# A change to a kernel

A Trainium2 kernel in raw Bass. Each change is traced through the code before it is run; then its result is given, and at the end why.

## The inputs

From the reference program:

~~~python
kernel_name = 'mk_vit_tower_d4_tok_img256_r4_88068c'
~~~

The reference program's inputs, by name, type and shape:

~~~text
x: float32 [128, 64, 64, 1]
L0_tok_p_w: float32 [32, 3]
L0_tok_p_b: float32 [32]
L0_tok_fw: float32 [4, 2, 32, 32, 12, 12, 2]
L0_tok_w1_w: float32 [4, 32, 32]
L0_tok_w1_b: float32 [4, 32]
L0_tok_w2_w: float32 [4, 32, 32]
L0_tok_w2_b: float32 [4, 32]
L0_tok_q1_w: float32 [4, 32]
L0_tok_q1_b: float32 [4]
L0_tok_q2_w: float32 [1, 4]
L0_tok_q2_b: float32 [1]
L0_attn_q_weight: float32 [64, 64]
L0_ffn_gate_w: float32 [64, 8]
L0_ffn_gate_b: float32 [8]
L0_ffn_w1: float32 [8, 64, 256]
L0_ffn_b1: float32 [8, 256]
L0_ffn_w2: float32 [8, 256, 64]
L0_ffn_b2: float32 [8, 64]
L1_attn_wqv_w: float32 [1536, 64]
L1_attn_wqv_b: float32 [1536]
L1_attn_wk: float32 [8, 64]
L1_attn_fanin_w: float32 [64, 64]
L1_attn_fanin_b: float32 [64]
L1_ffn_router_w: float32 [8, 64]
L1_ffn_w1: float32 [8, 64, 64]
L1_ffn_b1: float32 [8, 64]
L1_ffn_w2: float32 [8, 64, 64]
L1_ffn_b2: float32 [8, 64]
L2_attn_Wqkv: float32 [192, 64]
L2_attn_ln1_g: float32 [64]
L2_attn_ln1_b: float32 [64]
L2_attn_W1: float32 [64, 64]
L2_attn_b1: float32 [64]
L2_attn_W2: float32 [64, 64]
L2_attn_b2: float32 [64]
L2_attn_ln2_g: float32 [64]
L2_attn_ln2_b: float32 [64]
L2_ffn_Wr: float32 [64, 8]
L2_ffn_br: float32 [8]
L2_ffn_W1: float32 [8, 64, 128]
L2_ffn_b1: float32 [8, 128]
L2_ffn_W2: float32 [8, 128, 64]
L2_ffn_b2: float32 [8, 64]
L2_ffn_gamma: float32 [64]
L2_ffn_beta: float32 [64]
L3_attn_w_norm1: float32 [64]
L3_attn_w_qkv: float32 [64, 192]
L3_attn_w_out: float32 [64, 64]
L3_attn_b_out: float32 [64]
L3_attn_w_norm2: float32 [64]
L3_ffn_W_gat: float32 [64, 16]
L3_ffn_att_src: float32 [4, 4]
L3_ffn_att_dst: float32 [4, 4]
L3_ffn_b_gat: float32 [16]
L3_ffn_ln_gamma: float32 [16]
L3_ffn_ln_beta: float32 [16]
L3_ffn_W1: float32 [4, 64, 128]
L3_ffn_b1: float32 [4, 128]
L3_ffn_W2: float32 [4, 128, 64]
L3_ffn_b2: float32 [4, 64]
L3_ffn_edge_index: int32 [2, 262144]
~~~

## The kernel

This version passes the check below. Parts that the changes do not touch are left out, as marked.

~~~python
import numpy as np
from contextlib import ExitStack, contextmanager
import concourse.bass as bass
from concourse import mybir
F32 = mybir.dt.float32
I32 = mybir.dt.int32
BF16 = mybir.dt.bfloat16
ALU = mybir.AluOpType
ACT = mybir.ActivationFunctionType
AX = mybir.AxisListType.X
P = 128
NB = 128
S = 64
D = 64
TILES = NB * S // P
IT = 16
STEPS = TILES // IT
GT = 4
G = IT // GT
class Tower:
    def __init__(self, nc, ctx):
        self.nc = nc
        self.ctx = ctx
        self.bank = [ctx.enter_context(nc.psum_tensor(f"bank{i}", [P, 512], F32)) for i in range(8)]
# ... lines 25 to 29 left out
        self.ident, self.ones, self.upto, self.before, self.iota = c["ident"], c["ones"], c["upto"], c["before"], c["iota"]
# ... lines 31 to 33 left out
    def sb(self, name, shape, dt=F32, ctx=None):
        n = self.built[name] = self.built.get(name, 0) + 1
        return (ctx or self.ctx).enter_context(self.nc.sbuf_tensor(name if n == 1 else f"{name}_{n}", list(shape), dt))
# ... lines 37 to 41 left out
    def stage(self, *names):
        nc = self.nc
        sems = [self.sem(n) for n in names]
        with nc.Block() as block:
            yield (block, *sems)
        nc.all_engine_barrier()
        for n, s in zip(names, sems):
            if n.startswith("pool_"):
                nc.gpsimd.dma_reset(range(s.num, s.num + 1))
            nc.gpsimd.sem_clear(s)
        nc.all_engine_barrier()
# ... lines 53 to 55 left out
    def link(self, ins):
        self.n += 1
        ins.then_inc(self.sem, 1)
        self.eng.wait_ge(self.sem, self.n)
# ... lines 60 to 62 left out
KX, KYG, KQ = 2 * M1, 3, 4
# ... lines 64 to 119 left out
def fno_layout(x, p_w, p_b, fw, w1_w, w1_b, w2_w, w2_b, q1_w, q1_b, q2_w, q2_b):
# ... lines 121 to 144 left out
    b1 = np.zeros((LAYERS, 4, 32, 8), f32)
# ... lines 146 to 161 left out
def fno_prelude(t, d, f):
# ... lines 163 to 166 left out
    with ExitStack() as ctx:
        sb = lambda name, shape: t.sb("fp_" + name, shape, ctx=ctx)
# ... lines 169 to 176 left out
        with t.stage("even_in", "odd_in", "small_in", "fold_done", "fold_turned", "s_done", "s_moved", "b_sum", "qb_done", "own", "even_kept", "odd_kept", "proj_kept", "proj_ready") as \
# ... lines 178 to 221 left out
            def _(v):
# ... lines 223 to 229 left out
                eye = const["eye32"][:].unsqueeze(1).broadcast_to([P, 4, 32])
# ... lines 231 to 248 left out
        sb = lambda name, shape: t.sb("f_" + name, shape, ctx=ctx)
# ... lines 250 to 260 left out
def fno(t, d, ranks):
# ... lines 262 to 268 left out
    with ExitStack() as ctx:
# ... lines 270 to 272 left out
        sb = lambda name, shape, dt=F32: t.sb("f_" + name, shape, dt, ctx=ctx)
# ... lines 274 to 277 left out
        stage = sb("stage", [P, KYG, KX, 2, CH])
# ... lines 279 to 296 left out
        with t.stage(*names) as (block, g_loaded, x0_done, x0_moved, x1_done, x1_moved, lift_done, lift_moved, q0_done, q0_moved,
# ... lines 298 to 391 left out
            def _(pe):
# ... lines 393 to 422 left out
                def mix(u, half):
                    gi, l = u // LAYERS, u % LAYERS
                    for k4 in range(KX // 4):
# ... lines 426 to 434 left out
                        for j in range(4):
                            kx = k4 * 4 + j
                            for r in range(2):
                                for kg in range(KYG):
                                    for q in range(2):
# ... lines 440 to 444 left out
                                        first = w[:, lo:lo + 2 * CH]
# ... lines 446 to 550 left out
            def _(act):
# ... lines 552 to 594 left out
                def spread(u, ch, cg):
                    act.wait_ge(used, yi(u, ch, cg) + 1)
                    n0 = channel(cg, 0)
                    dst = dd.rearrange("p b r k m -> p b (r k m)").rearrange("p b (f c) -> p b f c", c=CH)[:, :, :, n0:n0 + 4]
                    act.activation(dst, t.bank[6 + cg % 2][:, 0:384].rearrange("p (b f c) -> p b f c", b=4, c=4), ACT.Copy).then_inc(f_moved, 1)
# ... lines 600 to 612 left out
                def in_modes(u, ch):
                    for b in range(4):
# ... lines 615 to 617 left out
                        act.activation(dst, t.bank[6 + b % 2][:, 0:288].rearrange("p (k m b) -> p k m b", k=KYG, b=2), ACT.Copy).then_inc(e_moved, 1)
                def head(gi):
                    act.wait_ge(q_added, CHUNKS * LAYERS * (gi + 1))
                    for hf in range(2):
                        act.activation(qa[:, hf, :], qa[:, hf, :], ACT.Relu, bias=f.qb[:, 0:1]).then_inc(relu_done, 1)
                    for n in range(2):
                        act.wait_ge(o_done, 2 * gi + n + 1)
                        act.activation(hq[:, n * 8:(n + 1) * 8, :], t.bank[n][:, :].rearrange("p (k d) -> p k d", d=D), ACT.Identity, bias=const["q2_b_rep"][:, 0:1]).then_inc(o_moved, 1)
# ... lines 626 to 695 left out
def norm_stage(t, src, dst, eps, centre=True, gain=None, shift=None, add_src=False):
    nc, n = t.nc, src.shape[1]
    mean, var, tmp = t.n_mean[:, 0:n], t.n_var[:, 0:n], t.n_tmp[:, 0:n, :]
    with t.stage("own", "centred", "squared", "var_ready", "std_ready") as (block, own, centred, squared, var_ready, std_ready):
        base = dst if centre else src
        @block.vector
        def _(v):
            c = Chain(v, own)
            if centre:
                c.link(v.tensor_reduce(mean, src, AX, ALU.add))
                c.link(v.tensor_scalar(mean, mean, -1.0 / D, None, ALU.mult))
                v.tensor_tensor(dst, src, bc(mean, D), ALU.add).then_inc(centred, 1)
            v.wait_ge(squared, 1)
            c.link(v.tensor_reduce(var, tmp, AX, ALU.add))
            v.tensor_scalar(var, var, 1.0 / D, eps, ALU.mult, ALU.add).then_inc(var_ready, 1)
            v.wait_ge(std_ready, 1)
# ... lines 712 to 720 left out
        def _(act):
            if centre:
                act.wait_ge(centred, 1)
            act.activation(tmp, base, ACT.Square).then_inc(squared, 1)
            act.wait_ge(var_ready, 1)
            act.activation(var, var, ACT.Sqrt).then_inc(std_ready, 1)
def turn_stage(t, src, dst):
    nc = t.nc
    with t.stage("turned", "moved") as (block, turned, moved):
# ... lines 730 to 739 left out
        def _(act):
            for g in range(G):
                act.wait_ge(turned, g + 1)
                act.activation(dst[0:D, g * 512:(g + 1) * 512], t.bank[g % 2][0:D, :], ACT.Copy).then_inc(moved, 1)
def l0_attention(t, q_w):
    nc = t.nc
    with ExitStack() as ctx:
        x = t.sb("a0_x", [P, IT, D], ctx=ctx)
        xt = t.sb("a0_xt", [D + 1, IT * P], ctx=ctx)
# ... lines 749 to 754 left out
        with nc.Fori(0, STEPS) as it:
# ... lines 756 to 758 left out
            with t.stage("q_done", "q_moved", "s_done", "a_ready", "v_done", "h_added") as (block, q_done, q_moved, s_done, a_ready, v_done, h_added):
                @block.tensor
                def _(pe):
# ... lines 762 to 768 left out
                    for g in range(G):
                        if g >= 2:
                            pe.wait_ge(q_moved, g - 1)
                        pe.matmul(t.bank[g % 2][0:D, :], q_w, xt[0:D, g * 512:(g + 1) * 512], start=True, stop=True).then_inc(q_done, 1)
# ... lines 773 to 794 left out
                def _(v):
                    def add(g):
                        v.wait_ge(v_done, g + 1)
                        hg = t.h[:, bass.ds(it * IT + g * GT, GT), :]
                        v.tensor_tensor(hg, hg, t.bank[4 + g % 2][:, 0:GT * D].rearrange("p (k d) -> p k d", d=D), ALU.add).then_inc(h_added, 1)
# ... lines 800 to 817 left out
        self.k1, self.k2, self.one, self.tot = [t.sb(f"{name}_{k}", [P, n], ctx=ctx)[:] for k in ("k1", "k2", "one", "tot")]
        self.p1, self.p2, self.lg = [t.sb(f"{name}_{k}", [P, n, e], ctx=ctx)[:] for k in ("p1", "p2", "lg")]
class TopOneGate:
# ... lines 821 to 827 left out
    def vector(self, v, c, bank, l_done, gates):
        b, t = self.b, self.t
        v.wait_ge(l_done, TILES // GT)
        c.link(v.tensor_tensor(b.lg, bank[:, :].rearrange("p (k e) -> p k e", e=8), self.gb.unsqueeze(1).broadcast_to([P, TILES, 8]), ALU.add))
        c.link(v.tensor_reduce(b.k1, b.lg, AX, ALU.max))
        v.tensor_tensor(b.lg, b.lg, bc(b.k1, 8), ALU.subtract).then_inc(self.shifted, 1)
        v.wait_ge(self.exped, 1)
        c.link(v.tensor_reduce(b.tot, b.lg, AX, ALU.add))
        c.link(v.reciprocal(b.tot, b.tot))
        pick_first_of(c, v, t, b.lg, b.k1, b.p1, b.one, 8)
        v.tensor_copy(b.one, b.k1).then_inc(self.picked, 1)
        v.wait_ge(self.counted, 1)
        within = t.bank[3][:, :].rearrange("p (k e) -> p k e", e=8)
        total = t.bank[4][:, :].rearrange("p (k e) -> p k e", e=8)
        for e in range(8):
            last = v.tensor_tensor_scan(b.p2[:, :, e], total[:, :, e], b.p1[:, :, e], 0.0, ALU.add, ALU.bypass)
        c.link(last)
        c.link(v.tensor_tensor(b.p2, b.p2, total, ALU.subtract))
        c.link(v.tensor_tensor(b.p2, b.p2, within, ALU.add))
        c.link(v.tensor_scalar(b.p2, b.p2, self.cap, None, ALU.is_le))
        c.link(v.tensor_tensor(b.p2, b.p2, b.p1, ALU.mult))
        return v.tensor_tensor(gates, b.p2, bc(b.tot, 8), ALU.mult)
# ... lines 850 to 857 left out
class TopTwoGate:
# ... lines 859 to 864 left out
    def vector(self, v, c, bank, l_done, gates):
        b, t = self.b, self.t
        lg = bank[:, :].rearrange("p (k e) -> p k e", e=8)
        v.wait_ge(l_done, TILES // GT)
        c.link(v.tensor_reduce(b.k1, lg, AX, ALU.max))
        v.tensor_tensor(b.lg, lg, bc(b.k1, 8), ALU.subtract).then_inc(self.shifted, 1)
        v.wait_ge(self.exped, 1)
        c.link(v.tensor_reduce(b.tot, b.lg, AX, ALU.add))
        c.link(v.reciprocal(b.tot, b.tot))
        c.link(v.tensor_tensor(b.lg, b.lg, bc(b.tot, 8), ALU.mult))
        pick_first_of(c, v, t, b.lg, b.k1, b.p1, b.one, 8)
        c.link(v.scalar_tensor_tensor(gates, b.p1, -4.0, b.lg, ALU.mult, ALU.add))
        pick_first_of(c, v, t, gates, b.k2, b.p2, b.one, 8)
        c.link(v.tensor_tensor(b.tot, b.k1, b.k2, ALU.add))
        c.link(v.tensor_scalar(b.tot, b.tot, 1e-12, None, ALU.max))
        c.link(v.reciprocal(b.tot, b.tot))
        c.link(v.tensor_tensor(b.p1, b.p1, b.p2, ALU.add))
        c.link(v.tensor_tensor(b.p1, b.p1, b.lg, ALU.mult))
        return v.tensor_tensor(gates, b.p1, bc(b.tot, 8), ALU.mult)
# ... lines 884 to 888 left out
class ImageGate:
# ... lines 890 to 895 left out
        self.spread = t.sb("e2_spread", [P, TILES, 8], ctx=ctx)
# ... lines 897 to 907 left out
    def vector(self, v, c, bank, l_done, gates):
        b, t = self.b, self.t
        c.link(v.memset(self.mean[D:D + 1, :], 1.0))
        v.wait_ge(l_done, TILES // GT)
        v.tensor_scalar(self.mean[0:D, :], bank[0:D, 0:P], 1.0 / S, None, ALU.mult).then_inc(self.mean_ready, 1)
        v.wait_ge(self.logit_done, 1)
        self.softmax(v, c, t.bank[3][:, 0:8].unsqueeze(1), 1)
        v.tensor_tensor(self.rw[:], b.lg, bc(b.tot, 8), ALU.mult).then_inc(self.shares, 1)
        v.wait_ge(self.load_done, 1)
        load, over = b.p1[:, 0, :], b.p2[:, 0, :]
        c.link(v.tensor_scalar(load, t.bank[3][:, 0:8], float(S), None, ALU.mult))
        c.link(v.tensor_scalar(over, load, self.cap, None, ALU.is_gt))
        c.link(v.reciprocal(load, load))
        c.link(v.tensor_scalar(load, load, self.cap, -1.0, ALU.mult, ALU.add))
        c.link(v.tensor_scalar(load, load, 0.0, None, ALU.min))
        c.link(v.tensor_tensor(load, load, over, ALU.mult))
        c.link(v.tensor_scalar(load, load, 1.0, None, ALU.add))
        c.link(v.tensor_tensor(self.rw[:, 0, :], self.rw[:, 0, :], load, ALU.mult))
        self.softmax(v, c, self.rw[:], 2)
        c.link(v.tensor_tensor(b.lg, b.lg, bc(b.tot, 8), ALU.mult))
        pick_first_of(c, v, t, b.lg, b.k1, b.p1, b.one, 8)
        c.link(v.scalar_tensor_tensor(self.rw[:], b.p1, -4.0, b.lg, ALU.mult, ALU.add))
        pick_first_of(c, v, t, self.rw[:], b.k2, b.p2, b.one, 8)
        v.tensor_tensor(b.one, b.k2, b.k1, ALU.subtract).then_inc(self.apart, 1)
        v.wait_ge(self.exped, 3)
        c.link(v.tensor_scalar(b.tot, b.one, 1.0, None, ALU.add))
        c.link(v.reciprocal(b.tot, b.tot))
        c.link(v.tensor_tensor(b.p2, b.p2, bc(b.one, 8), ALU.mult))
        c.link(v.tensor_tensor(b.p1, b.p1, b.p2, ALU.add))
        c.link(v.tensor_tensor(b.p1, b.p1, bc(b.tot, 8), ALU.mult))
        v.tensor_tensor(self.spread[:], t.own_tile[:, :].unsqueeze(2).broadcast_to([P, TILES, 8]), b.p1.broadcast_to([P, TILES, 8]), ALU.mult).then_inc(self.spread_ready, 1)
        v.wait_ge(self.g_done, 1)
        return v.tensor_copy(gates, t.bank[4][:, :].rearrange("p (k e) -> p k e", e=8))
    def scalar(self, act):
# ... lines 942 to 945 left out
        act.activation(self.b.one, self.b.one, ACT.Exp).then_inc(self.exped, 1)
    def tensor(self, pe):
# ... lines 948 to 953 left out
        pe.matmul(t.bank[4][:, :], t.own_half[:, :], self.spread[:].rearrange("p k e -> p (k e)"), start=True, stop=True).then_inc(self.g_done, 1)
class ScoreGate:
    def __init__(self, t, ctx, scores):
        self.t, self.scores = t, scores
        self.b = GateBuffers(t, ctx, "e3", TILES, 4)
        self.apart, self.exped = [t.sem(n) for n in ("apart", "exped")]
    logits = None
    def vector(self, v, c, bank, l_done, gates):
        b, t = self.b, self.t
        pick_first_of(c, v, t, self.scores, b.k1, b.p1, b.one, 4)
        c.link(v.scalar_tensor_tensor(gates, b.p1, -1e30, self.scores, ALU.mult, ALU.add))
        pick_first_of(c, v, t, gates, b.k2, b.p2, b.one, 4)
        v.tensor_tensor(b.one, b.k2, b.k1, ALU.subtract).then_inc(self.apart, 1)
        v.wait_ge(self.exped, 1)
        c.link(v.tensor_scalar(b.tot, b.one, 1.0, None, ALU.add))
        c.link(v.reciprocal(b.tot, b.tot))
        c.link(v.tensor_tensor(b.p2, b.p2, bc(b.one, 4), ALU.mult))
        c.link(v.tensor_tensor(b.p1, b.p1, b.p2, ALU.add))
        return v.tensor_tensor(gates, b.p1, bc(b.tot, 4), ALU.mult)
    def scalar(self, act):
        act.wait_ge(self.apart, 1)
        act.activation(self.b.one, self.b.one, ACT.Exp).then_inc(self.exped, 1)
    def tensor(self, pe):
        pass
def experts(t, name, make_gate, E, F, act_fn, w1, b1, w2, b2, pick, base, finish, gain=None, shift=None, beside=None):
    nc = t.nc
# ... lines 980 to 985 stand in the diff
        x = sb("x", [P, IT, 2, D])
        sq = sb("sq", [P, IT, D])
        mean, var = sb("mean", [P, IT]), sb("var", [P, IT])
# ... lines 989 to 1003 stand in the diff
                def _(sp):
                    beside.fetch_all(sp, loaded)
                @block.gpsimd
                def _(p):
                    p.wait_ge(loaded, 32)
                    rounds = FIRST_SENDS // STEP_SENDS
                    for n in range(rounds):
                        if n < 2 * GS:
                            p.wait_ge(xt_moved, n // 2 + 1)
                        else:
                            p.wait_ge(y_done, (n - 2 * GS) * GS * units // (rounds - 2 * GS) + 1)
# ... lines 1015 to 1018 left out
            def _(pe):
                def turn_in(j):
                    pe.wait_ge(x_ready, j // 4 + 1)
                    if j >= 2:
                        pe.wait_ge(xt_moved, j - 1)
                    for k in range(GT):
                        last = pe.transpose(t.bank[j % 2][:, k * P:(k + 1) * P], x[:, j % 4 * GT + k].rearrange("p a d -> p (a d)"), t.ident[:, :])
                    last.then_inc(xt_turned, 1)
                def logits(j):
                    if gate.logits is None:
                        return
                    if base != "own":
                        pe.wait_ge(xt_moved, j + 1)
                    for k in range(j * GT, (j + 1) * GT):
# ... lines 1033 to 1068 stand in the diff
                        last = pe.matmul(o_bank[:, k * D:(k + 1) * D], yt[:, g % 2, k * P:(k + 1) * P], t.fold[:, :], start=True, stop=True)
                    last.then_inc(o_done, 1)
                for j in range(GS):
                    turn_in(j)
                    if base == "own":
                        logits(j)
                    elif j >= 1:
                        logits(j - 1)
                if base != "own":
# ... lines 1078 to 1101 stand in the diff
                def squares(i):
                    act.wait_ge(centred, i + 1)
                    act.activation(sq[:], x[:, :, 0, :], ACT.Square).then_inc(squared, 1)
                def root(i):
                    act.wait_ge(var_ready, i + 1)
                    act.activation(var[:], var[:], ACT.Sqrt).then_inc(std_ready, 1)
                def final_squares(i):
                    act.wait_ge(centred, CK + i + 1)
                    act.activation(sq[:], acc[:, i * IT:(i + 1) * IT, :], ACT.Square).then_inc(squared, 1)
                for i in range(CK):
                    squares(i)
                    root(i)
                    for j in range(4 * i, 4 * i + 4):
                        act.wait_ge(xt_turned, j + 1)
                        act.activation(xt[:, j * 512:(j + 1) * 512], t.bank[j % 2][:, :], ACT.Copy).then_inc(xt_moved, 1)
                gate.scalar(act)
                def turned_gates(g):
# ... lines 1119 to 1130 stand in the diff
                    if n == 2:
                        turned_gates(1)
                    if s == 2 and g >= 1:
                        move_out(g - 1)
                    if s == 3 and 1 <= g < GS - 1:
                        turned_gates(g + 1)
# ... lines 1137 to 1143 stand in the diff
                        root(CK + g // 4 - 1)
                move_out(GS - 1)
                if finish == "norm":
                    final_squares(CK - 1)
                    root(2 * CK - 1)
            @block.vector
            def _(v):
                c = Chain(v, own)
                def norm_in(i):
# ... lines 1153 to 1155 left out
                    if i >= 1:
                        v.wait_ge(xt_turned, 4 * i)
                        if base == "own":
                            v.wait_ge(l_done, 4 * i)
                    v.tensor_tensor(x[:, :, 0, :], hi, bc(mean[:], D), ALU.add).then_inc(centred, 1)
                    v.wait_ge(squared, i + 1)
                    c.link(v.tensor_reduce(var[:], sq[:], AX, ALU.add))
                    v.tensor_scalar(var[:], var[:], 1.0 / D, 1e-5, ALU.mult, ALU.add).then_inc(var_ready, 1)
                    v.wait_ge(std_ready, i + 1)
                    c.link(v.reciprocal(mean[:], var[:]))
                    v.tensor_tensor(x[:, :, 1, :], x[:, :, 0, :], bc(mean[:], D), ALU.mult)
                    c.link(v.tensor_tensor(x[:, :, 0, :], x[:, :, 0, :], bc(mean[:], D), ALU.mult))
                    v.sem_inc(x_ready, 1)
                    if base is not None:
                        c.link(v.tensor_copy(acc[:, i * IT:(i + 1) * IT, :], x[:, :, 0, :]))
                def gate_unit(n):
# ... lines 1172 to 1177 stand in the diff
                    v.wait_ge(o_done, g + 1)
                    if base is None:
                        c.link(v.tensor_copy(a, o))
                    else:
                        c.link(v.tensor_tensor(a, a, o, ALU.add))
                    v.sem_inc(o_used, 1)
# ... lines 1184 to 1197 left out
                def norm_out_a(i):
# ... lines 1199 to 1201 left out
                    v.tensor_tensor(ai, ai, bc(mean[:], D), ALU.add).then_inc(centred, 1)
                def norm_out_b(i):
                    v.wait_ge(squared, CK + i + 1)
                    c.link(v.tensor_reduce(var[:], sq[:], AX, ALU.add))
                    v.tensor_scalar(var[:], var[:], 1.0 / D, 1e-5, ALU.mult, ALU.add).then_inc(var_ready, 1)
                def norm_out_c(i):
                    hi, ai = t.h[:, i * IT:(i + 1) * IT, :], acc[:, i * IT:(i + 1) * IT, :]
                    v.wait_ge(std_ready, CK + i + 1)
                    c.link(v.reciprocal(mean[:], var[:]))
                    c.link(v.tensor_tensor(ai, ai, bc(mean[:], D), ALU.mult))
                    c.link(v.tensor_tensor(ai, ai, gain.unsqueeze(1).broadcast_to([P, IT, D]), ALU.mult))
                    c.link(v.tensor_tensor(ai, ai, shift.unsqueeze(1).broadcast_to([P, IT, D]), ALU.add))
# ... lines 1214 to 1227 stand in the diff
                        add_out(done)
                    if done is not None and finish == "guard":
                        guard_out(done)
                    if done is not None and finish == "norm":
                        norm_out_a(done)
                    if finish == "norm" and 4 <= g < GS and g % 4 == 1 and s == 2:
                        norm_out_b(g // 4 - 1)
                    if finish == "norm" and 4 <= g < GS and g % 4 == 1 and s == 4:
                        norm_out_c(g // 4 - 1)
                if finish == "norm":
                    norm_out_b(CK - 1)
                    norm_out_c(CK - 1)
def dense_stage(t, src_t, w, dst, width, base=None, K=D + 1):
    per = 512 // width if width > D else GT
    IT = dst.shape[1]
    with t.stage("m_done", "m_moved") as (block, m_done, m_moved):
# ... lines 1244 to 1261 left out
def linear_attention(t, xt, wq, wkv, qt, k, va, out):
    nc = t.nc
    with ExitStack() as ctx:
# ... lines 1265 to 1315 left out
        with t.stage("kv_done", "r_ready", "o_done", "o_used", "own") as (block, kv_done, r_ready, o_done, o_used, own):
            @block.tensor
            def _(pe):
                def outs(g):
                    pe.wait_ge(r_ready, g + 1)
                    if g >= 2:
                        pe.wait_ge(o_used, g - 1)
# ... lines 1323 to 1340 left out
            def _(v):
                c = Chain(v, own)
                mask = t.heads[:].unsqueeze(1).broadcast_to([D, GT, D])
                def divide(g):
# ... lines 1345 to 1349 left out
                    v.tensor_tensor(out[:, g * GT:(g + 1) * GT, :], o[:, :, 0:D], dn, ALU.mult).then_inc(o_used, 1)
# ... lines 1351 to 1363 left out
def act_dense_stage(t, xt, w, dst, func):
    with t.stage("m_done", "m_moved") as (block, m_done, m_moved):
        @block.tensor
        def _(pe):
            for g in range(G):
                if g >= 2:
                    pe.wait_ge(m_moved, g - 1)
                pe.matmul(t.bank[g % 2][0:D, :], w, xt[0:D + 1, g * 512:(g + 1) * 512], start=True, stop=True).then_inc(m_done, 1)
# ... lines 1372 to 1376 left out
def attention_buffers(t, ctx, name):
# ... lines 1378 to 1380 left out
    xt = t.sb(name + "_xt", [D + 1, IT * P], ctx=ctx)
# ... lines 1382 to 1390 left out
def l2_attention(t, wq, wkv, g1, b1, w1, w2, g2, b2):
    nc = t.nc
    with ExitStack() as ctx:
        x, y, z, xt, qt, va = attention_buffers(t, ctx, "a2")
# ... lines 1395 to 1411 left out
def l3_attention(t, n1, wq, wkv, wo, n2):
    nc = t.nc
    with ExitStack() as ctx:
        x, y, z, xt, qt, va = attention_buffers(t, ctx, "a3")
# ... lines 1416 to 1428 left out
def l1_attention(t, wq, wk, wvf, wvb, fan, fan_b, by_row):
# ... lines 1430 to 1432 left out
    with ExitStack() as ctx:
        sb = lambda name, shape: t.sb("a1_" + name, shape, ctx=ctx)
# ... lines 1435 to 1438 left out
        xt = sb("xt", [D + 1, 2, GP, P])
# ... lines 1440 to 1464 left out
        with t.stage(*names) as (block, own, centred, squared, var_ready, std_ready, x_ready, xt_turned, xt_moved,
# ... lines 1466 to 1468 left out
            def _(p):
# ... lines 1470 to 1472 left out
                for one in sent:
                    p.wait_ge(one, 16 * TILE_SENDS * TILES // SENDS)
            @block.vector
            def _(v):
                c = Chain(v, own)
                def centre(g):
# ... lines 1479 to 1481 left out
                    if g >= 1:
                        v.wait_ge(xt_turned, 2 * g)
                    v.tensor_tensor(x[:, :, 0, :], hg, bc(mean[:], D), ALU.add).then_inc(centred, 1)
                def variance(g):
                    v.wait_ge(squared, g + 1)
                    c.link(v.tensor_reduce(var[:], sq[:], AX, ALU.add))
                    v.tensor_scalar(var[:], var[:], 1.0 / D, 1e-5, ALU.mult, ALU.add).then_inc(var_ready, 1)
                def scaled(g):
                    hg = t.h[:, g * GP:(g + 1) * GP, :]
                    v.wait_ge(std_ready, g + 1)
                    c.link(v.reciprocal(mean[:], var[:]))
                    v.tensor_tensor(x[:, :, 1, :], x[:, :, 0, :], bc(mean[:], D), ALU.mult)
                    v.tensor_tensor(x[:, :, 0, :], x[:, :, 0, :], bc(mean[:], D), ALU.mult).then_inc(x_ready, 1)
                    v.wait_ge(x_ready, g + 1)
                    c.link(v.tensor_tensor(hg, hg, x[:, :, 0, :], ALU.add))
                    c.link(v.tensor_tensor(hg, hg, fan_b.unsqueeze(1).broadcast_to([P, GP, D]), ALU.add))
                def gated(g):
# ... lines 1499 to 1535 left out
            def _(act):
                def turned_in(g, j):
                    act.wait_ge(xt_turned, 2 * g + j + 1)
# ... lines 1539 to 1548 left out
                    last.then_inc(xt_moved, 1)
                def keys(k):
                    act.wait_ge(xt_moved, k // 4 + 1)
# ... lines 1552 to 1556 left out
                def squares(g):
                    act.wait_ge(centred, g + 1)
                    act.activation(sq[:], x[:, :, 0, :], ACT.Square).then_inc(squared, 1)
                def root(g):
                    act.wait_ge(var_ready, g + 1)
                    act.activation(var[:], var[:], ACT.Sqrt).then_inc(std_ready, 1)
# ... lines 1563 to 1565 left out
                def log(k):
                    act.wait_ge(den_done, k + 1)
                    act.activation(ln[:], den_b[:, :], ACT.Ln, bias=1.0).then_inc(ln_done, 1)
# ... lines 1569 to 1580 left out
                def backs(k):
                    act.wait_ge(vb_done, k + 1)
                    act.activation(vb[:, k % 2].rearrange("p m c w -> p (m c w)"), any_b[:, :], ACT.Copy).then_inc(vb_moved, 1)
# ... lines 1584 to 1591 left out
                def outs(k):
# ... lines 1593 to 1595 left out
                    act.activation(ot[:, k // GP % 2, k % GP, :], out_b[:, k % 2 * S:k % 2 * S + S], ACT.Copy).then_inc(o_moved, 1)
                def gate(g):
# ... lines 1598 to 1788 left out
def rank_items(n):
    first = (46, 22, 22, 22, 16)
# ... lines 1791 to 1802 left out
        sb = lambda name, shape, dt=F32: t.sb("r_" + name, shape, dt, ctx=ctx)
# ... lines 1804 to 1844 left out
        sb = lambda name, shape, dt=F32: t.sb("s_" + name, shape, dt, ctx=ctx)
# ... lines 1846 to 1895 left out
def graph_attention(t, d, start, wg, att_src, att_dst, b_gat, gamma, beta, scores):
    nc = t.nc
    NEG = -1e30
    with ExitStack() as outer:
        tails = t.sb("g_tails", [P, CHUNKS_E, 3, 20], ctx=outer)
        with ExitStack() as ctx:
# ... lines 1902 to 1905 left out
            xt = sb("xt", [D + 1, IT * P])
# ... lines 1907 to 1926 left out
            first = sb("first", [P, 2], I32)
# ... lines 1928 to 1944 left out
            def chunk(fetched, now):
                with t.stage("f_loaded", "own", "staged", "pool_gathered", "em", "ee_ready", "st_ready", "sent") as (block, loaded, own, staged, gathered, em, ee_ready, st_ready, sent):
                    if fetched is not None:
                        c_in, k_in = fetched
                        @block.gpsimd
                        def _(p):
                            p.wait_ge(staged, 1)
                            p.indirect_dma_start(out=g0[:, k_in, :], out_offset=None, in_=d["table"], in_offset=bass.IndirectOffsetOnAxis(ap=first[:, k_in:k_in + 1], axis=0)).then_inc(gathered, 16)
# ... lines 1953 to 1967 left out
                    def _(v):
                        c = Chain(v, own)
                        if fetched is not None:
# ... lines 1971 to 1975 left out
                            v.tensor_copy(first[:, k_in:k_in + 1], begin[:]).then_inc(staged, 1)
# ... lines 1977 to 2029 left out
        with ExitStack() as ctx:
# ... lines 2031 to 2072 left out
            with t.stage("turned", "moved", "own", "sent") as (block, turned, moved, own, sent):
# ... lines 2074 to 2094 left out
                def _(sp):
                    sp.wait_ge(own, 2)
# ... lines 2097 to 2100 left out
        with ExitStack() as ctx:
# ... lines 2102 to 2114 left out
            with t.stage("own", "staged", "pool_gathered", "diffs", "exped", "var_ready", "std_ready") as (block, own, staged, gathered, diffs, exped, var_ready, std_ready):
# ... lines 2116 to 2123 left out
                def _(act):
# ... lines 2125 to 2127 left out
                    act.wait_ge(var_ready, 1)
                    act.activation(s2[:], s2[:], ACT.Sqrt).then_inc(std_ready, 1)
                @block.vector
                def _(v):
# ... lines 2132 to 2169 left out
                    v.tensor_scalar(s2[:], s2[:], 1.0 / 16, 1e-5, ALU.mult, ALU.add).then_inc(var_ready, 1)
                    v.wait_ge(std_ready, 1)
# ... lines 2172 to 2201 left out
def with_bias(w, b):
    return np.concatenate([w, b[None]], 0)
def experts_in(w1):
    E, _, F = w1.shape
    return w1.transpose(1, 0, 2).reshape(D, E * F // (2 * P), 2, P).transpose(2, 0, 1, 3).reshape(P, E * F // (2 * P), P)
def experts_bias(b1):
    return b1.reshape(-1, P).T
def experts_out(w2):
    E, F, _ = w2.shape
    return w2.reshape(E * F // P, P, D).transpose(1, 0, 2)
def tower_layout(inp):
    w = {}
    w["a0_q"] = inp["L0_attn_q_weight"]
    for key, pre, gate in (("e0", "L0_ffn_", None), ("e1", "L1_ffn_", None)):
        w[key + "_w1"], w[key + "_b1"] = experts_in(inp[pre + "w1"]), experts_bias(inp[pre + "b1"])
        w[key + "_w2"] = experts_out(inp[pre + "w2"])
        w[key + "_b2"] = inp[pre + "b2"]
    for key, pre in (("e2", "L2_ffn_"), ("e3", "L3_ffn_")):
        w[key + "_w1"], w[key + "_b1"] = experts_in(inp[pre + "W1"]), experts_bias(inp[pre + "b1"])
# ... lines 2221 to 2228 stand in the diff
    w["e2_gamma"], w["e2_beta"] = rows(inp["L2_ffn_gamma"]), rows(inp["L2_ffn_beta"])
    qv = with_bias(inp["L1_attn_wqv_w"].T, inp["L1_attn_wqv_b"])
    w["a1_q"], w["a1_vf"] = qv[:, 0:512], qv[:, 512:1024]
    w["a1_vb"] = qv[:, 1024:].reshape(D + 1, 4, 2, D).transpose(0, 2, 1, 3).reshape(D + 1, 512)
    w["a1_k"] = np.tile(inp["L1_attn_wk"].T, (2, 1))
# ... lines 2234 to 2245 left out
    w["gat_src"] = np.tile(inp["L3_ffn_att_src"].reshape(1, 16), (D, 1))
    w["gat_dst"] = np.tile(inp["L3_ffn_att_dst"].reshape(1, 16), (D, 1))
# ... lines 2248 to 2254 left out
def load_stage(t, pairs):
    with t.stage("f_loaded") as (block, loaded):
        @block.sync
        def _(sp):
            for dst, src in pairs:
                sp.dma_start(dst[:], src).then_inc(loaded, 16)
            sp.wait_ge(loaded, 16 * len(pairs))
def vit_tower(nc, const, fno_in, weights, edges, out):
    with ExitStack() as ctx:
# ... lines 2264 to 2269 left out
        for name, shape, dt in (("listed", [P, COLS, 2], I32), ("sorted1", [LISTED, 2], I32), ("sorted2", [LISTED + 1, 2], I32),
                                ("place1", [LISTED], I32), ("place2", [LISTED, 1], I32), ("starts", [NODES + 1], I32),
                                ("table", [NODES, TB], F32), ("states", [LISTED, ST], F32), ("carries", [ROWS + 1, ST], F32)):
            d[name] = nc.dram_tensor(name, shape, dt, kind="Internal").ap()
# ... lines 2274 to 2281 left out
        w = {k: t.sb("sw_" + k, a.shape) for k, a in weights.items()}
        start = t.sb("start", [P, 2, TILES], I32)
        scores = t.sb("scores", [P, TILES, 4])
# ... lines 2285 to 2287 left out
        with ExitStack() as side:
            by_row = Scatter(t, side, "by_row", COLS, d["place2"].rearrange("(p c) w -> p (c w)", p=P),
                             d["sorted1"].rearrange("(p c) w -> p c w", p=P), d["sorted2"])
            experts(t, "e0", lambda ctx: TopOneGate(t, ctx, w["e0_gate"][:], w["e0_gate_b"][:]), 8, 256, ACT.Relu, w["e0_w1"], w["e0_b1"], w["e0_w2"], w["e0_b2"], w["pick"], None, "guard",
                    beside=by_row)
            l1_attention(t, w["a1_q"][:], w["a1_k"][:], w["a1_vf"][:], w["a1_vb"][:], w["a1_out"][:], w["a1_out_b"][:], by_row)
# ... lines 2294 to 2303 stand in the diff
                sp.dma_start(out, t.h[:]).then_inc(sent, 16)
                sp.wait_ge(sent, 16)
FNO_INPUTS = ["p_w", "p_b", "fw", "w1_w", "w1_b", "w2_w", "w2_b", "q1_w", "q1_b", "q2_w", "q2_b"]
def kernel(**inputs):
# ... lines 2308 to 2312 left out
    def dram(prefix, group):
        aps = {}
        for k, a in group.items():
            arrays[prefix + k] = a
            aps[k] = nc.dram_tensor(prefix + k, a.shape, mybir.dt.from_np(a.dtype), kind="ExternalInput").ap()
# ... lines 2318 to 2326 left out
~~~

## The check

Each version is built for the chip and then run in the instruction-level simulator with its race detector on. The run must end, and the outputs must be finite and agree with the reference within bounds. A version can fail by a data race, a semaphore race, a deadlock, NaN or inf, wrong values, a read of memory that it has not written, or a refusal by the build. The simulator fills memory that was never written with NaN and refuses most reads of bytes that still belong to an earlier tile.

## Change 1, to the kernel above

~~~diff
--- before.py
+++ after.py
@@ -980,6 +980,7 @@
     CK, GS = TILES // IT, TILES // GT
     units = E * F // P
     shared = max(1, F // P)
+    pairs = units // 2
     HR = 6
     with ExitStack() as ctx:
         sb = lambda n, shape: t.sb(f"{name}_{n}", shape, ctx=ctx)
@@ -989,15 +990,16 @@
         xt = sb("xt", [P, TILES * P])
         acc = sb("acc", [P, TILES, D])
         gates = sb("gates", [P, TILES, E])
-        gate_t = sb("gate_t", [E, 2, 512])
+        gate_t = sb("gate_t", [P, 2, 512])
         hid = sb("hid", [P, HR, 512])
         yt = sb("yt", [P, 2, 512])
-        names = ["own", "centred", "squared", "var_ready", "std_ready", "x_ready", "xt_turned", "xt_moved", "l_done", "gates_ready",
+        each = sb("each", [P, 2, GT, P // E, E])
+        names = ["own", "centred", "squared", "var_ready", "std_ready", "x_ready", "xt_turned", "xt_moved", "l_done", "each_ready",
                  "gt_turned", "gt_moved", "u_done", "u_moved", "g_spread", "gated", "y_done", "y_moved", "o_done", "o_used"]
         gate = make_gate(ctx)
-        h_bank, g_bank, y_bank, o_bank, l_bank = t.bank[0:3], t.bank[3:5], t.bank[5:7], t.bank[7], t.bank[2]
+        h_bank, g_bank, y_bank, o_bank, l_bank = t.bank[0:4], t.bank[4:6], t.bank[6], t.bank[7], t.bank[2]
         gate_sems = [n for n in ("shifted", "exped", "picked", "counted", "mean_ready", "logit_done", "shares", "load_done", "apart", "spread_ready", "g_done")]
-        with t.stage(*names, *gate_sems, "f_loaded", "pool_first0", "pool_first1") as (block, own, centred, squared, var_ready, std_ready, x_ready, xt_turned, xt_moved, l_done, gates_ready,
+        with t.stage(*names, *gate_sems, "f_loaded", "pool_first0", "pool_first1") as (block, own, centred, squared, var_ready, std_ready, x_ready, xt_turned, xt_moved, l_done, each_ready,
                                              gt_turned, gt_moved, u_done, u_moved, g_spread, gated, y_done, y_moved, o_done, o_used, *_, loaded, sent0, sent1):
             if beside is not None:
                 @block.sync
@@ -1033,36 +1035,47 @@
                         last = gate.logits(pe, x[:, k % IT, 0, :] if base == "own" else xt, k, l_bank)
                     last.then_inc(l_done, 1)
                 def turn_gates(g):
-                    if g >= 2:
-                        pe.wait_ge(o_used, g - 1)
+                    if g >= 3:
+                        pe.wait_ge(o_used, g - 2)
+                    pe.wait_ge(each_ready, g + 1)
                     for k in range(GT):
-                        last = pe.transpose(o_bank[0:E, k * P:(k + 1) * P], gates[:, g * GT + k, :], t.ident[:, :])
+                        last = pe.transpose(o_bank[:, k * P:(k + 1) * P], each[:, g % 2, k].rearrange("p a e -> p (a e)"), t.ident[:, :])
                     last.then_inc(gt_turned, 1)
-                def first(n):
-                    g, u = n // units, n % units
-                    if n >= 3:
-                        pe.wait_ge(u_moved, n - 2)
-                    half = slice(u % 2 * D, u % 2 * D + D)
-                    pe.matmul(h_bank[n % 3][:, :], w1[half, u // 2, :], xt[half, g * 512:(g + 1) * 512], start=True, stop=True).then_inc(u_done, 1)
-                def spread(m):
-                    g, v = m // (units // shared), m % (units // shared)
+                def firsts(p):
+                    g, v = p // pairs, p % pairs
+                    if p >= 2:
+                        pe.wait_ge(u_moved, 2 * p - 2)
+                    for j in range(2):
+                        half = slice(j * D, j * D + D)
+                        pe.matmul(h_bank[2 * (p % 2) + j][:, :], w1[half, v, :], xt[half, g * 512:(g + 1) * 512], start=True, stop=True).then_inc(u_done, 1)
+                def spreads(p):
+                    g, v = p // pairs, p % pairs
                     if v == 0:
                         pe.wait_ge(gt_moved, g + 1)
-                    if m >= 2:
-                        pe.wait_ge(gated, shared * (m - 1))
-                    pe.matmul(g_bank[m % 2][:, :], pick[0:E, v, :], gate_t[0:E, g % 2, :], start=True, stop=True).then_inc(g_spread, 1)
-                def second(n):
-                    g, u = n // units, n % units
-                    if u == 0:
-                        if g >= 2:
-                            pe.wait_ge(y_moved, g - 1)
-                        pe.matmul(y_bank[g % 2][0:D, :], b2[0:E, :], gate_t[0:E, g % 2, :], start=True, stop=False, skip_group_check=True)
-                    pe.wait_ge(gated, n + 1)
-                    half = slice(u % 2 * D, u % 2 * D + D)
-                    pe.matmul(y_bank[g % 2][half, :], w2[:, u, :], hid[:, n % HR, :], start=(u == 1), stop=(u >= units - 2), skip_group_check=True).then_inc(y_done, 1)
+                    if shared == 1:
+                        for j in range(2):
+                            if p >= 1:
+                                pe.wait_ge(gated, 2 * p - 1 + j)
+                            half = slice(j * D, j * D + D)
+                            pe.matmul(g_bank[j][:, :], pick[half, 2 * v + j, :], gate_t[half, g % 2, :], start=True, stop=True).then_inc(g_spread, 1)
+                    else:
+                        if p >= 2:
+                            pe.wait_ge(gated, 2 * (p - 1))
+                        pe.matmul(g_bank[p % 2][:, :], pick[:, v, :], gate_t[:, g % 2, :], start=True, stop=True).then_inc(g_spread, 1)
+                def seconds(p):
+                    g, v = p // pairs, p % pairs
+                    if v == 0:
+                        if g >= 1:
+                            pe.wait_ge(y_moved, g)
+                        pe.matmul(y_bank[0:D, :], b2[0:E, :], gate_t[0:E, g % 2, :], start=True, stop=False, skip_group_check=True)
+                    pe.wait_ge(gated, 2 * p + 2)
+                    for j in range(2):
+                        n = 2 * p + j
+                        half = slice(j * D, j * D + D)
+                        pe.matmul(y_bank[half, :], w2[:, 2 * v + j, :], hid[:, n % HR, :], start=(j == 1 and v == 0), stop=(v == pairs - 1), skip_group_check=True).then_inc(y_done, 1)
                 def turn_out(g):
                     pe.wait_ge(y_moved, g + 1)
-                    pe.wait_ge(gt_moved, min(g + 2, GS))
+                    pe.wait_ge(gt_moved, min(g + 3, GS))
                     if g >= 1:
                         pe.wait_ge(o_used, g)
                     for k in range(GT):
@@ -1078,24 +1091,23 @@
                     logits(GS - 1)
                 gate.tensor(pe)
                 pe.wait_ge(xt_moved, GS)
-                pe.wait_ge(gates_ready, 1)
                 turn_gates(0)
-                first(0)
-                first(1)
+                firsts(0)
+                firsts(1)
                 pe.wait_ge(gt_moved, 1)
                 turn_gates(1)
-                spread(0)
-                for n in range(GS * units):
-                    g, u = n // units, n % units
-                    if n + 2 < GS * units:
-                        first(n + 2)
-                    if (n + 1) % shared == 0 and (n + 1) // shared < GS * units // shared:
-                        spread((n + 1) // shared)
-                    second(n)
-                    if u == 2 and g >= 1:
+                spreads(0)
+                for p in range(GS * pairs):
+                    g, v = p // pairs, p % pairs
+                    if p + 2 < GS * pairs:
+                        firsts(p + 2)
+                    if p + 1 < GS * pairs:
+                        spreads(p + 1)
+                    seconds(p)
+                    if v == 0 and 1 <= g < GS - 1:
+                        turn_gates(g + 1)
+                    if v == 1 and g >= 1:
                         turn_out(g - 1)
-                        if g + 1 < GS:
-                            turn_gates(g + 1)
                 turn_out(GS - 1)
             @block.scalar
             def _(act):
@@ -1119,12 +1131,12 @@
                     act.wait_ge(gt_turned, g + 1)
                     if g >= 2:
                         act.wait_ge(y_done, (g - 1) * units)
-                    act.activation(gate_t[0:E, g % 2, :], o_bank[0:E, :], ACT.Copy).then_inc(gt_moved, 1)
+                    act.activation(gate_t[:, g % 2, :], o_bank[:, :], ACT.Copy).then_inc(gt_moved, 1)
                 def move_out(g):
                     act.wait_ge(y_done, (g + 1) * units)
                     if g >= 2:
                         act.wait_ge(o_done, g - 1)
-                    act.activation(yt[:, g % 2, :], y_bank[g % 2][:, :], ACT.Copy).then_inc(y_moved, 1)
+                    act.activation(yt[:, g % 2, :], y_bank[:, :], ACT.Copy).then_inc(y_moved, 1)
                 turned_gates(0)
                 for n in range(GS * units):
                     g, s = n // units, n % units
@@ -1137,7 +1149,7 @@
                     act.wait_ge(u_done, n + 1)
                     if n >= HR:
                         act.wait_ge(y_done, n - HR + 1)
-                    act.activation(hid[:, n % HR, :], h_bank[n % 3][:, :], act_fn, bias=b1[:, s:s + 1]).then_inc(u_moved, 1)
+                    act.activation(hid[:, n % HR, :], h_bank[n % 4][:, :], act_fn, bias=b1[:, s:s + 1]).then_inc(u_moved, 1)
                     if finish == "norm" and g % 4 == 1 and g >= 4 and s == 1:
                         final_squares(g // 4 - 1)
                     if finish == "norm" and g % 4 == 1 and g >= 4 and s == 3:
@@ -1172,6 +1184,10 @@
                     v.wait_ge(u_moved, n + 1)
                     v.wait_ge(g_spread, n // shared + 1)
                     v.tensor_tensor(hid[:, n % HR, :], hid[:, n % HR, :], g_bank[n // shared % 2][:, :], ALU.mult).then_inc(gated, 1)
+                def repeat(g):
+                    if g >= 2:
+                        v.wait_ge(gt_turned, g - 1)
+                    v.tensor_copy(each[:, g % 2], gates[:, g * GT:(g + 1) * GT, :].unsqueeze(2).broadcast_to([P, GT, P // E, E])).then_inc(each_ready, 1)
                 def take_out(g):
                     a = acc[:, g * GT:(g + 1) * GT, :]
                     o = o_bank[:, 0:GT * D].rearrange("p (k d) -> p k d", d=D)
@@ -1214,14 +1230,17 @@
                     c.link(v.tensor_tensor(hi, hi, ai, ALU.add))
                 for i in range(CK):
                     norm_in(i)
-                gate.vector(v, c, l_bank, l_done, gates[:]).then_inc(gates_ready, 1)
-                v.wait_ge(gates_ready, 1)
+                c.link(gate.vector(v, c, l_bank, l_done, gates[:]))
+                repeat(0)
+                repeat(1)
                 for n in range(GS * units + units):
                     g, s = n // units, n % units
                     if g < GS:
                         gate_unit(n)
+                    if s == 0 and 1 <= g < GS - 1:
+                        repeat(g + 1)
                     done = None
-                    if s == 2 and g >= 1:
+                    if s == 3 and g >= 1:
                         take_out(g - 1)
                         done = (g - 1) // 4 if g % 4 == 0 else None
                     if done is not None and finish == "add":
@@ -2221,8 +2240,12 @@
         w[key + "_w2"] = experts_out(inp[pre + "W2"])
         w[key + "_b2"] = inp[pre + "b2"]
     w["fold"] = np.concatenate([np.eye(D), np.eye(D)], 0).astype(np.float32)
-    w["pick"] = np.repeat(np.eye(8, dtype=np.float32)[:, :, None], P, 2)
-    w["pick_pairs"] = np.repeat(np.eye(8, dtype=np.float32).reshape(8, 4, 2), D, 2)
+    one = np.repeat(np.eye(8, dtype=np.float32)[:, :, None], P, 2)
+    two = np.repeat(np.eye(8, dtype=np.float32).reshape(8, 4, 2), D, 2)
+    rest = lambda a: np.zeros((D - 8,) + a.shape[1:], np.float32)
+    w["pick"] = np.concatenate([one, rest(one), 0 * one, rest(one)], 0)
+    w["pick_half"] = np.concatenate([one, rest(one), one, rest(one)], 0)
+    w["pick_pairs"] = np.concatenate([two, rest(two), two, rest(two)], 0)
     w["e0_gate"], w["e0_gate_b"] = inp["L0_ffn_gate_w"], rows(inp["L0_ffn_gate_b"])
     w["e1_gate"] = inp["L1_ffn_router_w"].T
     w["e2_gate"] = with_bias(inp["L2_ffn_Wr"], inp["L2_ffn_br"])
@@ -2294,10 +2317,10 @@
         find_starts(t, d, start)
         experts(t, "e1", lambda ctx: TopTwoGate(t, ctx, w["e1_gate"][:]), 8, 64, ACT.Gelu, w["e1_w1"], w["e1_b1"], w["e1_w2"], w["e1_b2"], w["pick_pairs"], "kept", "add")
         l2_attention(t, w["a2_q"][:], w["a2_kv"][:], w["a2_ln1_g"][:], w["a2_ln1_b"][:], w["a2_w1"][:], w["a2_w2"][:], w["a2_ln2_g"][:], w["a2_ln2_b"][:])
-        experts(t, "e2", lambda ctx: ImageGate(t, ctx, w["e2_gate"][:]), 8, 128, ACT.Gelu, w["e2_w1"], w["e2_b1"], w["e2_w2"], w["e2_b2"], w["pick"], "own", "norm", w["e2_gamma"][:], w["e2_beta"][:])
+        experts(t, "e2", lambda ctx: ImageGate(t, ctx, w["e2_gate"][:]), 8, 128, ACT.Gelu, w["e2_w1"], w["e2_b1"], w["e2_w2"], w["e2_b2"], w["pick_half"], "own", "norm", w["e2_gamma"][:], w["e2_beta"][:])
         l3_attention(t, w["a3_norm1"][:], w["a3_q"][:], w["a3_kv"][:], w["a3_out"][:], w["a3_norm2"][:])
         graph_attention(t, d, start, w["gat_w"][:], w["gat_src"][:], w["gat_dst"][:], w["gat_b_gat"][:], w["gat_ln_gamma"][:], w["gat_ln_beta"][:], scores)
-        experts(t, "e3", lambda ctx: ScoreGate(t, ctx, scores[:]), 4, 128, ACT.Gelu, w["e3_w1"], w["e3_b1"], w["e3_w2"], w["e3_b2"], w["pick"], None, "add")
+        experts(t, "e3", lambda ctx: ScoreGate(t, ctx, scores[:]), 4, 128, ACT.Gelu, w["e3_w1"], w["e3_b1"], w["e3_w2"], w["e3_b2"], w["pick_half"], None, "add")
         with t.stage("sent") as (block, sent):
             @block.sync
             def _(sp):
~~~

### Trace

1. The diff, in order.
- `pairs = units // 2`; `gate_t` grows to all 128 partitions; new `each` [P,2,GT,P//E,E]; `gates_ready` becomes `each_ready`; `h_bank` = banks 0-3, `g_bank` = 4-5, `y_bank` = 6 only, `o_bank` = 7, `l_bank` = 2.
- PE: `turn_gates` transposes `each`; `firsts`, `spreads` and `seconds` go by pairs; `turn_out` and the main loop are reordered.
- ACT: moves all of `o_bank`, reads the single `y_bank` and `h_bank[n % 4]`.
- DVE: `repeat`, `c.link` on the gate's last instruction, `take_out` at s == 3.
- Layout: `pick`, `pick_half` and `pick_pairs` have 128 rows; e2 and e3 take `pick_half`.

2. Shapes. (units, shared, pairs) are e0 (16,2,8), e1 (4,1,2), e2 (8,1,4), e3 (4,1,2); GS = 16. `each` per tile is P//E·E = 128 columns, so the transpose is 128×128 and fills 128 columns of bank 7; four fill 512. The copy's input, `unsqueeze(2).broadcast_to([P, GT, P // E, E])`, matches `each[:, g % 2]`. All 128 rows of `gate_t` are therefore written before any matmul reads them.

3. Do the picks select the right expert? After the transpose, row r holds gate r % E, and 64 % 8 = 64 % 4 = 0, so row 64+e repeats row e. The pick rows are 8+56+8+56 = 128. For e3, column 2v+j is at most 3, and among rows 0-7 only row c is 1 in column c, which gives expert c. For e1, `two` gives experts 2u and 2u+1 to unit u. For e0 K is 128 and the lower copy is `0 * one`, so nothing counts twice; units 2v and 2v+1 share expert v. Values agree.

4. Does PE overwrite banks 2, 3 or 4 while a gate still reads them? `firsts(1)` writes banks 2 and 3, later `spreads(0)` bank 4. Before both, `turn_gates(0)` has `pe.wait_ge(each_ready, g + 1)`. `repeat(0)` gives that increment after `c.link(gate.vector(...))`, whose wait covers the gate's last read, including e2's copy from bank 4. The link also orders `gates` before `repeat` reads it. Closed; the removed `gates_ready` pair is replaced.

5. `h_bank`: unit n = 2p+j lands in bank 2(p%2)+j = n % 4, as ACT reads it. `firsts(p)` waits u_moved 2p-2, covering units 2p-4 and 2p-3. At p=2 that is 2, at p=31 it is 60. The two row halves write different banks, as the Trainium skill's PSUM page requires of different row tiles.

6. `g_bank`. With shared 1, unit 2p+j uses bank j of the pair; its last reader is unit 2p+j-2, complete at gated 2p-1+j, the value waited. With shared 2, bank p%2 was last read by unit 2p-3, gated 2p-2, also the value waited. DVE waits g_spread n+1 or n//2+1, which counts the increments made.

7. `y_bank` is single now. `seconds` at v=0, g≥1 waits y_moved g; `move_out(g-1)` gives it after y_done g·units, so the read of group g-1 lies between the two groups' writes. Flags: b2 starts on rows 0-63, then j=0 accumulates; j=1, v=0 starts on rows 64-127. `first_mm` clears only the quadrants written, by the Trainium skill's PSUM page, so the halves do not disturb each other.

8. Bank 7. PE order is tg0, tg1, tg2, to0, tg3, to1, ..., tg15, to13, to14, to15. tg1 follows the explicit gt_moved 1. tg2 has no o_used wait; is gt_moved 2 known? `spreads(pairs)`, issued at p = pairs-1, waits gt_moved 2, ahead of it. tg3 waits o_used 1 after to0; tg15 waits o_used 13 after to12. `turn_out(g)` waits gt_moved g+3 since tg(g+2) precedes it, clipped to 16. Each writer sees its previous reader finished.

9. `each` slot: `repeat(g)` waits gt_turned g-1, which is `turn_gates(g-2)` finished, on its last transpose; PE matmuls complete in order by the TensorE page. Count: 2 + 14 (g=1..14) = 16, and tg15 needs 16. `gate_t` slot: `turned_gates(g)` waits y_done (g-1)·units, so group g-2's seconds, and the spreads issued earlier, are complete.

10. Can the single `y_bank` deadlock? Take units 4, group g, p = 2g. `firsts(p+2)` needs u_moved 2p+2, units s=0,1; ACT does these before `move_out(g-1)`, with y_done needed only 2p-4. `spreads(p+1)` needs gated up to 2p+2; DVE has both spreads(p) results, and `repeat(g+1)` after s=0 needs only gt_turned g. Then `seconds(p)` needs y_moved g, which ACT reaches at s=2 on y_done 4g, already given. tg(g+1) needs each_ready g+2 from s=0 and take_out(g-2) from the prior group. Next p: `firsts` needs s=3 moved; ACT's `turned_gates(g+1)` needs gt_turned g+2, just issued. `take_out(g-1)` at s=3 follows gate_unit s=3, so `seconds` gets its inputs before `turn_out(g-1)` feeds DVE. No cycle.

11. The start and end: ACT at n=2 needs gt_turned 2, and tg1 precedes `spreads(0)` without needing ACT beyond gt_moved 1. The tail: `move_out(15)` follows ACT's loop, `turn_out(15)` waits o_used 15, from DVE at g=15... corrected: take_out(14) is at g=15, s=3, fed by to14 at (15,1). `take_out(15)` runs at g=16, s=3, present even with units 4.

12. e2's norm tail: norm_out_a(0) moves to g=4, s=3, still before ACT's `final_squares` at g=5, s=1. That ACT wait depends on to3 at (4,1), which needs y_moved 4 from g=4, s=2. norm_out_b at g=5, s=2 follows; `root` at s=3 comes after ACT's own s=2 and s=3 units. It advances.

13. `hid` ring: unit n waits y_done n-5, matching second(n-6). Space: `each` adds 4 KiB and `pick_half` 4 KiB per partition; the other new rows add no bytes per partition. The whole total cannot be formed, since several buffers are left out.

14. The riskiest new access is the single `y_bank` rewritten for each group, closed by `pe.wait_ge(y_moved, g)`. No printed line leaves a fault; the remaining doubt is unseen space. The forecast is a pass.

Verdict before the run: it passes the check (chance of passing: 87 in 100).

### Result

The version passed the check. It also gave the right result on a Trainium2 chip.

## Why change 1 passed

A near version deadlocked:

~~~text
DeadlockException: Deadlock detected!
simulate(): machine quiescent with 14 timeline(s) still parked — deadlock:
  Core 0: PE waits for DVE, DVE waits for PE.
  The program has branches, so an instruction said to be still to come may never run.
  Core 0: PE is stuck at I-46083 (Matmult, kernel.py:1075): gated (Sem193) is 19 and must be >= 20. DVE I-48336 (TensorTensor, kernel.py:1186) would add 1, but comes 3 instructions after I-48331, where DVE is stuck; 492 more instructions would add to it.
[cut]
~~~

From that version to this one:

~~~diff
--- before.py
+++ after.py
@@ -1241,5 +1241,5 @@
                         repeat(g + 1)
                     done = None
-                    if s == 2 and g >= 1:
+                    if s == 3 and g >= 1:
                         take_out(g - 1)
                         done = (g - 1) // 4 if g % 4 == 0 else None
~~~

The easiest place to break was the order between PE and DVE around `take_out`. PE works by pairs: at v = 1 it runs `seconds(p)`, which waits `pe.wait_ge(gated, 2 * p + 2)`, and only afterwards calls `turn_out(g - 1)`. DVE's `take_out(g - 1)` waits `v.wait_ge(o_done, g + 1)`, evaluated with its own argument, for that `turn_out`. The pair at v = 1 is units s = 2 and s = 3, so both must be gated before DVE may wait. `if s == 3 and g >= 1:` puts `take_out` after the `gate_unit` of s = 3.

With `s == 2` the message shows PE short by one: gated is 19 and must be 20. With 16 units (likely e0), g = 1 and v = 1 give p = 9, which needs 2·9 + 2 = 20. Units 0 to 18 give 19, and unit 19 is s = 3. DVE is parked 3 instructions before the multiply that would add it, likely on the copy held by the `o_done` wait, whose value the cut message does not print. The rule comes from the code's waits and is confirmed by the message.

The trace in hindsight. The forecast was right. Step 10 decided it: it put `take_out(g-1)` after the unit s = 3 and saw that `seconds` then gets its inputs before `turn_out(g-1)`. It ran this by hand for 4 units; the near version stopped at 19 of 20, which fits 16 units, and the same order holds there. Recounted: the 16 `each_ready` increments, the `h_bank` wait of 60 at p = 31, the `hid` wait n-5 and the 4 KiB each for `each` and `pick_half`. Step 13 left the space total open because buffers are left out; the passing build settles that.

To carry over. When one engine's work is regrouped into pairs, check that every consumer on another engine that waits for a step issued after the pair has first supplied both halves that the pair itself waits for.
